# Global attention, channel gate, window attention and a grouped convolution gate

A Trainium2 kernel in Tile, and a series of changes to it. Each change is traced through the code, then its result is given.

The first phase loops over 2 images and 8 chunks of 512 tokens: TensorE projects queries, keys and values, which go to DRAM, while `Square` on ScalarE and the `norms` matmuls collect per-head norms. The largest norms set `flag`, which picks the arm without a softmax shift or the arm with one. Each arm walks 1024 slots of (image, chunk, head group, key block), issuing `scores` one slot ahead of `products`, and steps the generators of `stage` and `convolve` in between. `stage` applies the masked mix, the channel gate (`ca1`, `ca2`) and window attention, and `convolve` applies two banded 7x7 convolutions as a gate on the output. PSUM holds three two-bank `s` buffers and two one-bank `av` buffers; the framework adds the semaphores from tile accesses, and slots are reused once their earlier tile is released.

## The inputs

The reference program's inputs, by name, type and shape:

~~~text
x: float32 [2, 256, 64, 64]
L0_conv_mask: float32 [2, 1, 32, 32]
L0_conv_Wq: float32 [256, 256]
L0_conv_bq: float32 [256]
L0_conv_Wk: float32 [256, 256]
L0_conv_bk: float32 [256]
L0_conv_Wv: float32 [256, 256]
L0_conv_bv: float32 [256]
L0_conv_Wf: float32 [256, 512]
L0_conv_bf: float32 [256]
L1_conv_qkv_w: float32 [256, 768]
L1_conv_qkv_b: float32 [768]
L1_conv_out_w: float32 [256, 256]
L1_conv_out_b: float32 [256]
L1_conv_ca_w1: float32 [256, 64]
L1_conv_ca_b1: float32 [64]
L1_conv_ca_w2: float32 [64, 256]
L1_conv_ca_b2: float32 [256]
L1_conv_sa_w1: float32 [64, 4, 7, 7]
L1_conv_sa_b1: float32 [64]
L1_conv_bn1_g: float32 [64]
L1_conv_bn1_b: float32 [64]
L1_conv_bn1_m: float32 [64]
L1_conv_bn1_v: float32 [64]
L1_conv_sa_w2: float32 [256, 1, 7, 7]
L1_conv_sa_b2: float32 [256]
L1_conv_bn2_g: float32 [256]
L1_conv_bn2_b: float32 [256]
L1_conv_bn2_m: float32 [256]
L1_conv_bn2_v: float32 [256]
~~~

## The kernel

This version passes the check below.

~~~python
import math
from collections import deque
from contextlib import ExitStack
import concourse.bass as bass
import concourse.tile as tile
from concourse import mybir
from concourse.masks import make_identity
from concourse._compat import with_exitstack
F32 = mybir.dt.float32
I32 = mybir.dt.int32
AF = mybir.ActivationFunctionType
ALU = mybir.AluOpType
AX = mybir.AxisListType
PSUM = bass.MemoryType.PSUM
B, C, H, W = 2, 256, 64, 64
N = H * W
P = 128
KC = C // P
CH = 512
NCHUNK = N // CH
HEADS0, HD0 = 8, 32
NPAIR = HEADS0 // 2
HG = 4
NMB = N // P
PB = 4
NPIECE = NMB // PB
AHEAD = 2
HEADS1, HD1 = 4, 64
WS = 8
NW = W // WS
CR = 64
KS, PAD = 7, 3
WP = W + 2 * PAD
RB = 30
BLOCKS = ((0, 0, 24), (17, 24, 40), (34, 40, 64))
NG = C // 4
UG = 8
NU = NG // UG
UW = UG * KS
EPS = 1e-5
SCALE0 = 1.0 / math.sqrt(HD0)
SAFE = 60.0
@with_exitstack
def conv_seq_kernel(ctx: ExitStack, tc: tile.TileContext, a, out):
    nc = tc.nc
    const = ctx.enter_context(tc.tile_pool(name="const", bufs=1))
    dram = ctx.enter_context(tc.tile_pool(name="dram", bufs=1, space=bass.MemoryType.DRAM))
    ps = ctx.enter_context(tc.tile_pool(name="ps", bufs=3, space=PSUM))
    ps1 = ctx.enter_context(tc.tile_pool(name="ps1", bufs=2, space=PSUM))
    def psum2(name):
        return ps.tile([P, 2, CH], F32, tag="s", name=name)
    ident = const.tile([P, P], F32, name="ident")
    make_identity(nc, ident)
    ones = const.tile([P, P], F32, name="ones")
    nc.gpsimd.memset(ones, 1.0)
    headsum = const.tile([P, 32], F32, name="headsum")
    nc.gpsimd.memset(headsum, 0.0)
    for j in range(HG):
        nc.gpsimd.memset(headsum[32 * j : 32 * j + 32, j : j + 1], 1.0)
    def load(name, shape, src, eng, pool=const):
        t = pool.tile(shape, F32, name=name)
        eng.dma_start(t, src)
        return t
    xcs, ycs = [], []
    for u in range(2):
        t = const.tile([P, len(BLOCKS), UG, WP], F32, name=f"xc{u}")
        nc.gpsimd.memset(t, 0.0)
        nc.gpsimd.memset(t[0:1], 1.0)
        xcs.append(t)
        t = const.tile([P, 2, len(BLOCKS), WP], F32, name=f"yc{u}")
        nc.gpsimd.memset(t, 0.0)
        ycs.append(t)
    xo = const.tile([P, KC, WS, WP], F32, name="xo")
    nc.gpsimd.memset(xo, 0.0)
    pbd = []
    for u in range(2):
        t = const.tile([P, 8, P], F32, name=f"pbd{u}")
        nc.gpsimd.memset(t, 0.0)
        pbd.append(t)
    q_s = {
        (b, c): dram.tile([P, KC * CH], F32, name=f"qs_{b}_{c}")
        for b in range(B)
        for c in range(NCHUNK)
    }
    x_s = [dram.tile([H, C, WP], F32, name=f"xs_{b}") for b in range(B)]
    w1_s, w2_s = (dram.tile([NU, P, 32, UW], F32, name=f"w{i}s") for i in (1, 2))
    k_s, v_s = (
        {
            (b, g, p): dram.tile([P, PB * P], F32, name=f"{n}s_{b}_{g}_{p}")
            for b in range(B)
            for g in range(KC)
            for p in range(NPIECE)
        }
        for n in "kv"
    )
    nm = const.tile([P, B * NCHUNK], F32, name="nm")
    flag = const.tile([1, 1], I32, name="flag")
    with (
        tc.tile_pool(name="w0", bufs=1) as w0,
        tc.tile_pool(name="x0", bufs=3) as x0,
        tc.tile_pool(name="st0", bufs=2) as st0,
    ):
        def weight(n):
            return load(n, [P, KC, C], a[n].rearrange("(k p) o -> p k o", p=P), nc.scalar, w0)
        wq, wk, wv = weight("WqT"), weight("WkT"), weight("WvT")
        bias = {}
        for n in ("bq", "bk"):
            t = w0.tile([P, KC], F32, name=n)
            for g in range(KC):
                for j in range(HG):
                    h = HG * g + j
                    nc.scalar.dma_start(
                        t[32 * j : 32 * j + 32, g : g + 1], a[n][h % 2, :, h // 2 : h // 2 + 1]
                    )
            bias[n] = t
        for b in range(B):
            src = a["x"][b].rearrange("(k p) h w -> p k (h w)", p=P)
            for c in range(NCHUNK):
                x = x0.tile([P, KC, CH], F32, tag="x", name=f"x0_{b}_{c}")
                nc.sync.dma_start(x, src[:, :, c * CH : (c + 1) * CH])
                norms = ps1.tile([P, CH], F32, tag="av", name=f"nrm_{b}_{c}")
                for i, (n, w, eng) in enumerate((("q", wq, 0), ("k", wk, 1))):
                    s = psum2(f"{n}0_{b}_{c}")
                    for g in range(KC):
                        for kc in range(KC):
                            rhs = x[:, kc, :]
                            if n == "q":
                                rhs = rhs.rearrange("p (r w c) -> p w r c", r=WS, w=NW)
                            nc.tensor.matmul(
                                s[:, g, :],
                                w[:, kc, g * P : (g + 1) * P],
                                rhs,
                                start=(kc == 0),
                                stop=(kc == KC - 1),
                            )
                    t = st0.tile([P, KC, CH], F32, tag=n, name=f"{n}st_{b}_{c}")
                    sq = st0.tile([P, KC, CH], F32, tag="sq", name=f"{n}sq_{b}_{c}")
                    bt = bias["b" + n]
                    for g in range(KC):
                        nc.vector.tensor_scalar_add(t[:, g, :], s[:, g, :], bt[:, g : g + 1])
                        nc.scalar.activation(
                            sq[:, g, :], s[:, g, :], AF.Square, bias=bt[:, g : g + 1]
                        )
                    for g in range(KC):
                        r = 64 * i + 32 * g
                        nc.tensor.matmul(
                            norms[r : r + 32, :], headsum, sq[:, g, :], start=True, stop=True
                        )
                    if n == "q":
                        nc.sync.dma_start(q_s[b, c], t.rearrange("p g n -> p (g n)"))
                    else:
                        for g in range(KC):
                            nc.sync.dma_start(k_s[b, g, c], t[:, g, :])
                s = psum2(f"v0_{b}_{c}")
                sv = s.rearrange("p a (t o) -> p (a t) o", t=2)
                for m in range(4):
                    for kc in range(KC):
                        nc.tensor.matmul(
                            sv[:, m, :],
                            x[:, kc, m * P : (m + 1) * P],
                            wv[:, kc, :],
                            start=(kc == 0),
                            stop=(kc == KC - 1),
                        )
                v = st0.tile([P, KC, 4, P], F32, tag="v", name=f"vst_{b}_{c}")
                nc.scalar.copy(
                    v.rearrange("p g m d -> p m g d"),
                    sv.rearrange("p m (g d) -> p m g d", g=KC),
                )
                for g in range(KC):
                    nc.sync.dma_start(v_s[b, g, c], v[:, g].rearrange("p m d -> p (m d)"))
                i = b * NCHUNK + c
                nc.vector.tensor_reduce(nm[:, i : i + 1], norms, AX.X, ALU.max)
        top = w0.tile([P, 1], F32, name="top")
        nc.vector.tensor_reduce(top, nm, AX.X, ALU.max)
        row = psum2("toprow")
        nc.tensor.matmul(row[0:1, 0, 0:P], top, ident, start=True, stop=True)
        qk2 = w0.tile([1, 2], F32, name="qk2")
        nc.vector.tensor_reduce(
            qk2, row[0:1, 0, 0:P].rearrange("p (i r) -> p i r", i=2), AX.X, ALU.max
        )
        prod = w0.tile([1, 1], F32, name="prod")
        nc.vector.tensor_mul(prod, qk2[:, 0:1], qk2[:, 1:2])
        nc.vector.tensor_scalar(flag, prod, (SAFE / SCALE0) ** 2, None, ALU.is_le)
    wf = load("WfT", [P, 2 * KC, C], a["WfT"].rearrange("(k p) o -> p k o", p=P), nc.scalar)
    bv = load("bv", [P, KC], a["bv"], nc.scalar)
    bf = load("bf", [P, KC], a["bf"], nc.scalar)
    wqkv = load("qkv_w", [P, KC, 3 * C], a["qkv_w"].rearrange("(k p) o -> p k o", p=P), nc.scalar)
    bqkv = load("qkv_b", [P, 3 * KC], a["qkv_b"], nc.scalar)
    wo = load("out_w", [P, KC, C], a["out_w"].rearrange("(k p) o -> p k o", p=P), nc.scalar)
    bo = load("out_b", [P, KC], a["out_b"], nc.scalar)
    cw1 = load("ca_w1", [P, KC, CR], a["ca_w1"].rearrange("(k p) o -> p k o", p=P), nc.scalar)
    cb1 = load("ca_b1", [CR, 1], a["ca_b1"], nc.scalar)
    cw2 = load("ca_w2", [CR, C], a["ca_w2"], nc.scalar)
    cb2 = load("ca_b2", [P, KC], a["ca_b2"], nc.scalar)
    def batch_norm(name, t):
        g, beta, mean, var, cbias = (t[:, :, i] for i in range(5))
        sc, sh = (cwp.tile(list(g.shape), F32, name=name + i) for i in ("_sc", "_sh"))
        nc.vector.tensor_scalar_add(sc, var, EPS)
        nc.scalar.activation(sc, sc, AF.Sqrt)
        nc.vector.reciprocal(sc, sc)
        nc.vector.tensor_mul(sc, sc, g)
        nc.vector.tensor_sub(sh, cbias, mean)
        nc.vector.tensor_mul(sh, sh, sc)
        nc.vector.tensor_add(sh, sh, beta)
        return sc, sh
    cw = ExitStack()
    below = cw.enter_context(tc.tile_pool(name="below", bufs=1))
    below.tile([P, 25 * 1024], F32, name="room")
    cwp = cw.enter_context(tc.tile_pool(name="cw", bufs=1))
    rows = 32 + 4
    bn1 = cwp.tile([rows, NG, 5], F32, name="bn1")
    nc.gpsimd.dma_start(bn1, a["bn1"].rearrange("g s o -> (g s o)").partition_broadcast(rows))
    sc1, sh1 = batch_norm("bn1", bn1)
    raw1 = cwp.tile([rows, NG, KS], F32, name="raw1")
    m1 = cwp.tile([rows, NG, KS], F32, name="m1")
    nc.gpsimd.memset(m1, 0.0)
    src = a["sa_w1"].rearrange("(h g) k (y x) -> h k y g x", h=2, y=KS)
    for q in range(4):
        nc.gpsimd.dma_start(raw1[KS * q : KS * q + KS], src[q % 2, q // 2])
    nd = 4 * KS
    nc.vector.tensor_mul(
        m1[0:nd], raw1[0:nd], sc1[0:nd].unsqueeze(2).to_broadcast([nd, NG, KS])
    )
    nc.vector.tensor_copy(m1[32:33, :, PAD], sh1[32:33])
    hand = cwp.tile([1, NG, KS], F32, name="hand")
    nc.gpsimd.memset(hand, 0.0)
    nc.gpsimd.memset(hand[:, :, PAD : PAD + 1], 1.0)
    bn2 = cwp.tile([rows, 2, 16, 10], F32, name="bn2")
    nc.gpsimd.memset(bn2, 1.0)
    src = a["bn2"].rearrange("(h q j) s k -> h j q (s k)", h=2, j=4)
    for j in range(4):
        for h in range(2):
            nc.gpsimd.dma_start(
                bn2[KS * j : KS * j + KS, h], src[h, j].partition_broadcast(KS)
            )
            nc.gpsimd.dma_start(bn2[32 + j : 33 + j, h], src[h : h + 1, j])
    sc2, sh2 = batch_norm(
        "bn2", bn2.rearrange("p h q (s k) -> p (h q) s k", k=2)
    )
    raw2 = cwp.tile([rows, 16, 4, KS], F32, name="raw2")
    m2 = cwp.tile([rows, NU, 4, 2, KS], F32, name="m2")
    nc.gpsimd.memset(m2, 0.0)
    src = a["sa_w2"].rearrange("(h q j) k (y x) -> h k j y q x", h=2, j=4, y=KS)
    for i in range(4):
        for j in range(4):
            nc.gpsimd.dma_start(
                raw2[KS * j : KS * j + KS, :, i, :], src[i % 2, i // 2, j]
            )
    for i in range(4):
        h, k = i % 2, i // 2
        v = sc2.rearrange("p (h q) k -> p h q k", h=2)[:, h, :, k]
        nc.vector.tensor_mul(
            m2[0:nd, :, i],
            raw2[0:nd, :, i, :].rearrange("p (u q) x -> p u q x", q=2),
            v[0:nd].rearrange("p (u q) -> p u q", q=2).unsqueeze(3).to_broadcast(
                [nd, NU, 2, KS]
            ),
        )
        v = sh2.rearrange("p (h q) k -> p h q k", h=2)[:, h, :, k]
        nc.vector.tensor_copy(
            m2[32:36, :, i, :, PAD], v[32:36].rearrange("p (u q) -> p u q", q=2)
        )
    zero = cwp.tile([P, 32 * UW], F32, name="zero")
    nc.gpsimd.memset(zero, 0.0)
    for u in range(NU):
        for d in (w1_s, w2_s):
            nc.gpsimd.dma_start(d[u].rearrange("p m f -> p (m f)"), zero)
    r1_s = dram.tile([rows, NU, UW], F32, name="r1s")
    nc.gpsimd.dma_start(
        r1_s.rearrange("p u f -> p (u f)"), m1.rearrange("p g x -> p (g x)")
    )
    r2_s = dram.tile([rows, NU, UW], F32, name="r2s")
    nc.gpsimd.dma_start(
        r2_s.rearrange("p u f -> p (u f)"), m2.rearrange("p u i q x -> p (u i q x)")
    )
    h_s = dram.tile([1, NU, UW], F32, name="hs")
    nc.gpsimd.dma_start(
        h_s.rearrange("p u f -> p (u f)"), hand.rearrange("p g x -> p (g x)")
    )
    def spread(row, n):
        return row.rearrange("p u f -> u p f").to_broadcast([NU, n, UW])
    for d, m, sr, sq in ((w1_s, r1_s, 4, 1), (w2_s, r2_s, 1, 32)):
        band = d.rearrange("u p m f -> u (p m) f")
        for q in range(4):
            for dy in range(KS):
                r0, r1 = max(0, dy - PAD), min(RB, RB + dy - PAD)
                at0 = (sr * (1 + r0) + sq * q) * 32 + 1 + r0 - dy + PAD
                step = 32 * sr + 1
                nc.gpsimd.dma_start(
                    band[:, at0 : at0 + step * (r1 - r0 - 1) + 1 : step, :],
                    spread(m[KS * q + dy : KS * q + dy + 1], r1 - r0),
                )
            if d is w2_s or q == 0:
                at0 = 32 * sq * q
                nc.gpsimd.dma_start(
                    band[:, at0 + 1 : at0 + 1 + RB, :], spread(m[32 + q : 33 + q], RB)
                )
        if d is w1_s:
            nc.gpsimd.dma_start(band[:, 0:1, :], spread(h_s, 1))
    cw.close()
    nc.vector.tensor_scalar_mul(cb2, cb2, 0.5)
    s = psum2("bvf")
    for oc in range(KC):
        for kc in range(KC):
            nc.tensor.matmul(
                s[:, oc, 0:1],
                wf[:, KC + kc, oc * P : (oc + 1) * P],
                bv[:, kc : kc + 1],
                start=(kc == 0),
                stop=(kc == KC - 1),
            )
        nc.vector.tensor_add(bf[:, oc : oc + 1], s[:, oc, 0:1], bf[:, oc : oc + 1])
    for kc in range(KC):
        d = wf[:, kc, kc * P : (kc + 1) * P]
        nc.vector.tensor_sub(d, d, ident)
    def pipeline(arm, shifted, pools):
        kvp, qp, ep, fp, xpool, gp, wp, cp, wsp = pools
        slots = [
            (b, c, g, m)
            for b in range(B)
            for c in range(NCHUNK)
            for g in range(KC)
            for m in range(NMB)
        ]
        kts, vts, qts, xts, fts, mts = {}, {}, {}, {}, {}, {}
        es, acc, first = {}, {}, {}
        now = [0]
        later = deque()
        stages = deque()
        convs = deque()
        ahead = []
        def at(delay, action):
            later.append((now[0] + delay, action))
        def load_piece(n):
            if n * PB >= len(slots):
                return
            b, c, g, m = slots[n * PB]
            p = m // PB
            nm_ = f"{arm}_{b}_{c}_{g}_{p}"
            k = kvp.tile([P, PB * P], F32, tag="k", name=f"k{nm_}")
            nc.sync.dma_start(k, k_s[b, g, p])
            v = kvp.tile([P, PB, P], F32, tag="v", name=f"v{nm_}")
            nc.sync.dma_start(v, v_s[b, g, p].rearrange("p (m d) -> p m d", m=PB))
            kts[b, c, g, p], vts[b, c, g, p] = k, v
        def load_q(b, c):
            q = qp.tile([P, KC, CH], F32, tag="q", name=f"q{arm}_{b}_{c}")
            nc.sync.dma_start(q, q_s[b, c].rearrange("p (g n) -> p g n", g=KC))
            qts[b, c] = q
        def load_x(b, c):
            x = xpool.tile([P, KC, CH], F32, tag="x", name=f"x{arm}_{b}_{c}")
            src = a["x"][b].rearrange("(k p) h w -> p k (h w)", p=P)
            nc.sync.dma_start(x, src[:, :, c * CH : (c + 1) * CH])
            xts[b, c] = x
        def load_mask(b):
            h2 = H // 2
            mp = gp.tile([P, h2 + 2, h2 + 2], F32, tag="mp", name=f"mp{arm}_{b}")
            nc.sync.dma_start(mp[:, 1 : h2 + 1, 1 : h2 + 1], a["mask"][b].partition_broadcast(P))
            nc.gpsimd.tensor_copy(mp[:, 1 : h2 + 1, 0:1], mp[:, 1 : h2 + 1, 1:2])
            nc.gpsimd.tensor_copy(
                mp[:, 1 : h2 + 1, h2 + 1 : h2 + 2], mp[:, 1 : h2 + 1, h2 : h2 + 1]
            )
            nc.gpsimd.tensor_copy(mp[:, 0:1, :], mp[:, 1:2, :])
            nc.gpsimd.tensor_copy(mp[:, h2 + 1 : h2 + 2, :], mp[:, h2 : h2 + 1, :])
            mts[b] = mp
        def row_max(b, c, g):
            q = qts[b, c]
            mx = gp.tile([P, 4, HG, NCHUNK], F32, tag="mx", name=f"mx{arm}_{b}_{c}_{g}")
            for p in range(NPIECE):
                k = kvp.tile([P, PB * P], F32, tag="k", name=f"kx{arm}_{b}_{c}_{g}_{p}")
                nc.sync.dma_start(k, k_s[b, g, p])
                for nb in range(4):
                    for hh in range(2):
                        s = psum2(f"s1{arm}_{b}_{c}_{g}_{nb}_{p}_{hh}")
                        for h in range(2):
                            j = 2 * hh + h
                            r = slice(32 * j, 32 * j + 32)
                            nc.tensor.matmul(
                                s[:, h, :],
                                q[r, g, nb * P : (nb + 1) * P],
                                k[r, :],
                                start=True,
                                stop=True,
                            )
                        nc.vector.tensor_reduce(
                            mx[:, nb, 2 * hh : 2 * hh + 2, p], s, AX.X, ALU.max
                        )
            neg = gp.tile([P, 4, HG], F32, tag="neg", name=f"neg{arm}_{b}_{c}_{g}")
            nc.vector.tensor_reduce(neg, mx, AX.X, ALU.max, negate=True)
            rows = gp.tile([P, CH], F32, tag="rows", name=f"rows{arm}_{b}_{c}_{g}")
            for j in range(HG):
                s = psum2(f"sh{arm}_{b}_{c}_{g}_{j}")
                r = slice(32 * j, 32 * j + 1)
                for nb in range(4):
                    nc.tensor.matmul(
                        s[r, 0, nb * P : (nb + 1) * P],
                        neg[:, nb, j : j + 1],
                        ident,
                        start=True,
                        stop=True,
                    )
                nc.vector.tensor_copy(rows[r, :], s[r, 0, :])
            return rows
        shift = [None]
        def scores(i):
            b, c, g, m = slots[i]
            if shifted and m == 0:
                shift[0] = row_max(b, c, g)
            k, q = kts[b, c, g, m // PB], qts[b, c]
            cols = slice((m % PB) * P, (m % PB + 1) * P)
            tiles = [psum2(f"s{arm}_{i}_{hh}") for hh in range(2)]
            for j in range(HG):
                r = slice(32 * j, 32 * j + 32)
                o = tiles[j // 2][:, j % 2, :]
                nc.tensor.matmul(o, k[r, cols], q[r, g, :], start=True, stop=not shifted)
            if shifted:
                for j in range(HG):
                    r = slice(32 * j, 32 * j + 1)
                    o = tiles[j // 2][:, j % 2, :]
                    nc.tensor.matmul(o, ones[r, :], shift[0][r, :], start=False, stop=True)
            e = ep.tile([P, HG, CH], F32, tag="e", name=f"e{arm}_{i}")
            for hh in range(2):
                nc.scalar.activation(e[:, 2 * hh : 2 * hh + 2, :], tiles[hh], AF.Exp, scale=SCALE0)
            es[i] = e
        def products(i):
            b, c, g, m = slots[i]
            if m == 0:
                acc[0] = ps1.tile([P, CH], F32, tag="av", name=f"av{arm}_{i}")
                acc[1] = ep.tile([P, HG, CH], F32, tag="sum", name=f"sum{arm}_{i}", bufs=2)
            av, total = acc[0], acc[1]
            e, v = es[i], vts[b, c, g, m // PB]
            start, stop = m == 0, m == NMB - 1
            for j in range(HG):
                r = slice(32 * j, 32 * j + 32)
                nc.tensor.matmul(av[r, :], v[:, m % PB, r], e[:, j, :], start=start, stop=stop)
            if m > 0:
                nc.vector.tensor_add(total, first[0] if m == 1 else total, e)
            e = es.pop(i)
            if start:
                first[0] = e
            if stop:
                if g == 0:
                    fts[b, c] = fp.tile([P, KC, CH], F32, tag="f", name=f"f{arm}_{b}_{c}")
                f = fts[b, c]
                nc.scalar.copy(f[:, g, :], av)
                rd = fp.tile([P, CH], F32, tag="rd", name=f"rd{arm}_{i}")
                def denominators():
                    s = psum2(f"dn{arm}_{i}")
                    for j in range(HG):
                        r = slice(32 * j, 32 * j + 32)
                        nc.tensor.matmul(
                            s[r, 0, :], ones[:, 0:32], total[:, j, :], start=True, stop=True
                        )
                    nc.scalar.copy(rd, s[:, 0, :])
                def divide():
                    nc.vector.reciprocal(rd, rd)
                    nc.vector.tensor_mul(f[:, g, :], f[:, g, :], rd)
                at(2, denominators)
                at(3, divide)
        def mask(b, c):
            mp = mts[b]
            i0 = 4 * c + 1
            v = gp.tile([P, WS, H // 2 + 2], F32, tag="mv", name=f"mv{arm}_{b}_{c}")
            t = gp.tile([P, 2, WS, H // 2 + 2], F32, tag="mt", name=f"mt{arm}_{b}_{c}")
            t0 = t[:, 0, 0:4, :]
            nc.vector.tensor_scalar_mul(t0, mp[:, i0 : i0 + 4, :], 0.75)
            for o in range(2):
                nc.vector.scalar_tensor_tensor(
                    v[:, o : o + 7 : 2, :],
                    mp[:, i0 - 1 + 2 * o : i0 + 3 + 2 * o, :],
                    0.25,
                    t0,
                    ALU.mult,
                    ALU.add,
                )
            nc.vector.tensor_scalar_mul(t[:, 0], v, 0.75)
            nc.vector.tensor_scalar_mul(t[:, 1], v, 0.25)
            mc = gp.tile([P, CH], F32, tag="mc", name=f"mc{arm}_{b}_{c}")
            mw = mc.rearrange("p (w r c two) -> p two w r c", w=NW, r=WS, two=2)
            t4 = t.rearrange("p q r c -> p q c r")
            for o in range(2):
                for w in range(NW):
                    cc = slice(4 * w + 1, 4 * w + 5)
                    cn = slice(4 * w + 2 * o, 4 * w + 2 * o + 4)
                    nc.vector.tensor_add(
                        mw[:, o, w], t[:, 0, :, cc], t[:, 1, :, cn]
                    )
            return mc
        def stage(b, c):
            x, f = xts.pop((b, c)), fts.pop((b, c))
            if (b, c) == (B - 1, NCHUNK - 1):
                assert not convs
                ahead.append(convolve(b, conv_after[b, c]))
                next(ahead[0])
            tag = f"{arm}_{b}_{c}"
            mc = mask(b, c)
            yield
            s = psum2(f"hy{tag}")
            t = gp.tile([P, KC, CH], F32, tag="t", name=f"t{tag}")
            x1 = gp.tile([P, KC, CH], F32, tag="x1", name=f"x1{tag}")
            xw = [x[:, kc, :].rearrange("p (r w c) -> p w r c", r=WS, w=NW) for kc in range(KC)]
            for oc in range(KC):
                for kc in range(2 * KC):
                    nc.tensor.matmul(
                        s[:, oc, :],
                        wf[:, kc, oc * P : (oc + 1) * P],
                        xw[kc] if kc < KC else f[:, kc - KC, :],
                        start=(kc == 0),
                        stop=(kc == 2 * KC - 1),
                    )
            for oc in range(KC):
                nc.vector.scalar_tensor_tensor(
                    t[:, oc, :], s[:, oc, :], bf[:, oc : oc + 1], mc, ALU.add, ALU.mult
                )
                win = "p (w r c) -> p w r c"
                nc.vector.tensor_add(
                    x1[:, oc, :].rearrange(win, w=NW, r=WS),
                    t[:, oc, :].rearrange(win, w=NW, r=WS),
                    xw[oc],
                )
            nxt = (b, c + 1) if c + 1 < NCHUNK else (b + 1, 0)
            if nxt[0] < B:
                load_x(*nxt)
            yield
            s = psum2(f"ca1{tag}")
            for kc in range(KC):
                nc.tensor.matmul(
                    s[0:CR, 0, :], cw1[:, kc, :], x1[:, kc, :], start=(kc == 0), stop=(kc == KC - 1)
                )
            gt = gp.tile([CR, CH], F32, tag="g", name=f"g{tag}")
            nc.scalar.activation(gt, s[0:CR, 0, :], AF.Relu, bias=cb1)
            yield
            s = psum2(f"ca2{tag}")
            for oc in range(KC):
                nc.tensor.matmul(
                    s[:, oc, :], cw2[:, oc * P : (oc + 1) * P], gt, start=True, stop=True
                )
            t = gp.tile([P, KC, CH], F32, tag="t", name=f"sg{tag}")
            for oc in range(KC):
                nc.scalar.activation(
                    t[:, oc, :], s[:, oc, :], AF.Tanh, bias=cb2[:, oc : oc + 1], scale=0.5
                )
            nc.scalar.activation(t, t, AF.Copy, bias=0.5, scale=0.5)
            u = wp.tile([P, KC, CH], F32, tag="u", name=f"u{tag}")
            nc.vector.tensor_mul(u, x1, t)
            yield
            qk = wp.tile([P, 4, CH], F32, tag="qk", name=f"qk{tag}")
            for h in range(2):
                s = psum2(f"qk{tag}_{h}")
                for j in range(KC):
                    o = (2 * h + j) * P
                    for kc in range(KC):
                        nc.tensor.matmul(
                            s[:, j, :],
                            wqkv[:, kc, o : o + P],
                            u[:, kc, :],
                            start=(kc == 0),
                            stop=(kc == KC - 1),
                        )
                    n = 2 * h + j
                    nc.scalar.activation(
                        qk[:, n, :], s[:, j, :], AF.Identity, bias=bqkv[:, n : n + 1]
                    )
                yield
            v = wp.tile([P, 4, C], F32, tag="vw", name=f"vw{tag}")
            s = psum2(f"vw{tag}")
            sv = s.rearrange("p a (t o) -> p (a t) o", t=2)
            for t in range(4):
                for kc in range(KC):
                    nc.tensor.matmul(
                        sv[:, t, :],
                        u[:, kc, t * P : (t + 1) * P],
                        wqkv[:, kc, 2 * C : 3 * C],
                        start=(kc == 0),
                        stop=(kc == KC - 1),
                    )
            nc.scalar.copy(v, sv)
            yield
            s = psum2(f"sc{tag}")
            for hc in range(2):
                for t in range(4):
                    for w in range(2):
                        for h in range(2):
                            r = slice(64 * h, 64 * h + 64)
                            blk = 2 * t + hc
                            tok = slice(t * P + 64 * w, t * P + 64 * w + 64)
                            nc.tensor.matmul(
                                s[64 * w : 64 * w + 64, h, 64 * blk : 64 * blk + 64],
                                qk[r, hc, tok],
                                qk[r, 2 + hc, tok],
                                start=True,
                                stop=True,
                            )
            sb = s.rearrange("p u (n k) -> p (u n) k", k=64)
            mx = gp.tile([P, 16], F32, tag="mxw", name=f"mxw{tag}")
            nc.vector.tensor_reduce(mx, sb, AX.X, ALU.max)
            e = wp.tile([P, 16, 64], F32, tag="ew", name=f"ew{tag}")
            nc.vector.tensor_sub(e, sb, mx.unsqueeze(2).to_broadcast([P, 16, 64]))
            nc.scalar.activation(e, e, AF.Exp, scale=HD1**-0.5)
            yield
            rs = gp.tile([P, 16], F32, tag="rsw", name=f"rsw{tag}")
            nc.vector.tensor_reduce(rs, e, AX.X, ALU.add)
            nc.vector.reciprocal(rs, rs)
            for h in range(2):
                for w in range(2):
                    r = slice(64 * w, 64 * w + 64)
                    nc.vector.tensor_mul(
                        pbd[h][r, :, r],
                        e[r, 8 * h : 8 * h + 8, :],
                        rs[r, 8 * h : 8 * h + 8].unsqueeze(2).to_broadcast([64, 8, 64]),
                    )
            yield
            pt = wp.tile([P, 2, 8, P], F32, tag="qk", name=f"pt{tag}")
            for h in range(2):
                s = psum2(f"pt{tag}_{h}")
                st = s.rearrange("p a (n q) -> p (a n) q", q=P)
                for n in range(8):
                    nc.tensor.transpose(st[:, n, :], pbd[h][:, n, :], ident)
                nc.scalar.copy(pt[:, h], st)
                yield
            o = psum2(f"o{tag}")
            for hc in range(2):
                for t in range(4):
                    for h in range(2):
                        n = 2 * hc + h
                        nc.tensor.matmul(
                            o[64 * h : 64 * h + 64, hc, t * P : (t + 1) * P],
                            v[:, t, n * HD1 : (n + 1) * HD1],
                            pt[:, h, 2 * t + hc, :],
                            start=True,
                            stop=True,
                        )
            ot = wp.tile([P, KC, CH], F32, tag="ew", name=f"ot{tag}")
            for kc in range(KC):
                nc.scalar.activation(
                    ot[:, kc, :], o[:, kc, :], AF.Identity, bias=bqkv[:, 4 + kc : 5 + kc]
                )
            yield
            s = psum2(f"op{tag}")
            y = gp.tile([P, KC, CH], F32, tag="t", name=f"y{tag}")
            for oc in range(KC):
                for kc in range(KC):
                    nc.tensor.matmul(
                        s[:, oc, :],
                        wo[:, kc, oc * P : (oc + 1) * P],
                        ot[:, kc, :],
                        start=(kc == 0),
                        stop=(kc == KC - 1),
                    )
                nc.scalar.activation(y[:, oc, :], s[:, oc, :], AF.Identity, bias=bo[:, oc : oc + 1])
            yield
            for oc in range(KC):
                nc.vector.tensor_add(
                    xo[:, oc, :, PAD : PAD + W].rearrange("p r (w c) -> p w r c", c=WS),
                    y[:, oc, :].rearrange("p (w r c) -> p w r c", w=NW, r=WS),
                    u[:, oc, :].rearrange("p (w r c) -> p w r c", w=NW, r=WS),
                )
                nc.gpsimd.dma_start(
                    x_s[b][WS * c : WS * c + WS, oc * P : (oc + 1) * P, :].rearrange(
                        "r p w -> p r w"
                    ),
                    xo[:, oc],
                )
            if (b, c) in conv_after:
                convs.append(ahead.pop(0) if ahead else convolve(b, conv_after[b, c]))
        conv_after = {(b, NCHUNK - 1): (0, 1, 2) for b in range(B - 1)}
        conv_after[B - 1, 5] = (0, 1)
        conv_after[B - 1, NCHUNK - 1] = (2,)
        def convolve(b, blocks):
            nb = len(blocks)
            xs, w1s, w2s, ys = {}, {}, {}, {}
            dst = out[b].rearrange("(g i) r w -> i r g w", i=4)
            tag = f"{arm}_{b}_{blocks[0]}"
            def load_w(u):
                for ws, d, i in ((w1s, w1_s, 1), (w2s, w2_s, 2)):
                    t = wsp.tile([P, 32, UW], F32, tag="w", name=f"w{i}{tag}_{u}")
                    nc.sync.dma_start(t, d[u])
                    ws[u] = t
            def load_x(u):
                x = xs[u] = xcs[u % 2]
                for n, blk in enumerate(blocks):
                    r = BLOCKS[blk][0]
                    for q in range(4):
                        gs = slice(NG * q + UG * u, NG * q + UG * u + UG)
                        nc.sync.dma_start(x[4 + q : 4 + 4 * RB : 4, n], x_s[b][r : r + RB, gs, :])
            def conv1(u):
                if u >= NU:
                    return
                x, w = xs[u], w1s.pop(u).rearrange("p m (g d) -> p g d m", g=UG)
                s = psum2(f"c1{tag}_{u}")
                for q in range(2):
                    for d in range(KS):
                        for j in range(4):
                            nc.tensor.matmul(
                                s[32 * j : 32 * j + 32, q, 0 : nb * W],
                                w[:, 4 * q + j, d, :],
                                x[:, 0:nb, 4 * q + j, d : d + W],
                                start=(d == 0),
                                stop=(d == KS - 1),
                            )
                y = ys[u] = ycs[u % 2]
                nc.scalar.activation(
                    y[:, :, 0:nb, PAD : PAD + W],
                    s[:, :, 0 : nb * W].rearrange("p q (n x) -> p q n x", n=nb),
                    AF.Relu,
                )
            def conv2(u):
                y, w = ys.pop(u), w2s.pop(u).rearrange("p m (i q d) -> p q d (m i)", q=2, i=4)
                tiles = [psum2(f"c2{tag}_{u}_{hh}") for hh in range(2)]
                for q in range(2):
                    for d in range(KS):
                        for j in range(4):
                            r = slice(32 * j, 32 * j + 32)
                            nc.tensor.matmul(
                                tiles[j // 2][:, j % 2, q * nb * W : (q + 1) * nb * W],
                                w[r, q, d],
                                y[r, q, 0:nb, d : d + W],
                                start=(d == 0),
                                stop=(d == KS - 1),
                            )
                z = cp.tile([P, 2, 4, len(BLOCKS) * W], F32, tag="z", name=f"z{tag}_{u}")
                z = z[:, :, :, 0 : nb * W]
                for hh in range(2):
                    nc.scalar.activation(
                        z[:, :, 2 * hh : 2 * hh + 2, :],
                        tiles[hh][:, :, 0 : 2 * nb * W].rearrange("p j (q f) -> p q j f", q=2),
                        AF.Tanh,
                        scale=0.5,
                    )
                nc.scalar.activation(z, z, AF.Copy, bias=0.5, scale=0.5)
                return z
            def gate(u, z):
                x = xs.pop(u)
                z = z.rearrange("p q j (n x) -> p (q j) n x", n=nb)
                nc.vector.tensor_mul(
                    z, z, x[:, 0:nb, :, PAD : PAD + W].rearrange("p n g x -> p g n x")
                )
                for n, blk in enumerate(blocks):
                    x0, r0, r1 = BLOCKS[blk]
                    for i in range(4):
                        p0, p1 = (4 * (r + 1 - x0) + i for r in (r0, r1))
                        nc.gpsimd.dma_start(
                            dst[i, r0:r1, UG * u : UG * u + UG, :], z[p0 : p1 - 3 : 4, :, n, :]
                        )
            load_w(0)
            load_w(1)
            yield
            load_x(0)
            load_x(1)
            yield
            conv1(0)
            yield
            for u in range(NU):
                conv1(u + 1)
                yield
                z = conv2(u)
                yield
                gate(u, z)
                if u + 2 < NU:
                    load_w(u + 2)
                    load_x(u + 2)
                yield
        def run_convs():
            if convs and next(convs[0], convs) is convs:
                convs.popleft()
        def run_later():
            for _ in range(len(later)):
                due, action = later.popleft()
                if due <= now[0]:
                    action()
                else:
                    later.append((due, action))
        def run_stages():
            while stages:
                if next(stages[0], stages) is not stages:
                    return
                stages.popleft()
        load_q(0, 0)
        for n in range(AHEAD):
            load_piece(n)
        load_x(0, 0)
        load_mask(0)
        scores(0)
        for i, (b, c, g, m) in enumerate(slots):
            now[0] = i
            if m % PB == 0:
                load_piece(i // PB + AHEAD)
            if g == KC - 1 and m == 0:
                nxt = (b, c + 1) if c + 1 < NCHUNK else (b + 1, 0)
                if nxt[0] < B:
                    load_q(*nxt)
            if i + 1 < len(slots):
                scores(i + 1)
            products(i)
            if g == KC - 1 and m == NMB - 1:
                at(4, lambda b=b, c=c: stages.append(stage(b, c)))
                if c == NCHUNK - 1 and b + 1 < B:
                    at(32, lambda b=b: load_mask(b + 1))
            run_later()
            if i % 4 == 0:
                run_stages()
            if i % 4 == 2 or (i % 4 == 0 and (b, c) >= (B - 1, 6)):
                run_convs()
        while stages or convs or later:
            now[0] += 1
            run_later()
            run_stages()
            run_convs()
    def arm(name, shifted):
        with (
            tc.tile_pool(name=f"kv{name}", bufs=AHEAD + 1) as kvp,
            tc.tile_pool(name=f"q{name}", bufs=2) as qp,
            tc.tile_pool(name=f"e{name}", bufs=4) as ep,
            tc.tile_pool(name=f"f{name}", bufs=1) as fp,
            tc.tile_pool(name=f"x{name}", bufs=1) as xpool,
            tc.tile_pool(name=f"g{name}", bufs=1) as gp,
            tc.tile_pool(name=f"w{name}", bufs=1) as wp,
            tc.tile_pool(name=f"c{name}", bufs=2) as cp,
            tc.tile_pool(name=f"ws{name}", bufs=4) as wsp,
            tc.manual_schedule(),
        ):
            pipeline(name, shifted, (kvp, qp, ep, fp, xpool, gp, wp, cp, wsp))
    safe = nc.values_load(flag[0:1, 0:1], min_val=0, max_val=1)
    with tc.If(safe > 0) as cond:
        arm("a", False)
    with cond.Else():
        arm("b", True)
def _layout(inputs):
    import numpy as np
    t = {k: np.asarray(v) for k, v in inputs.items()}
    l0 = {k[len("L0_conv_") :]: v for k, v in t.items() if k.startswith("L0_conv_")}
    l1 = {k[len("L1_conv_") :]: v for k, v in t.items() if k.startswith("L1_conv_")}
    def cols(v):
        return v.reshape(-1, P).T
    def pairs(v):
        return v.reshape(NPAIR, 2, HD0).transpose(1, 2, 0)
    def shuffled(v):
        v = v.reshape((CR, 2, 2) + v.shape[1:])
        return np.moveaxis(v, (2, 0, 1), (0, 1, 2)).reshape((P, 2) + v.shape[3:])
    bn1 = np.stack([l1[n] for n in ("bn1_g", "bn1_b", "bn1_m", "bn1_v", "sa_b1")], 1)
    bn2 = np.stack([shuffled(l1[n]) for n in ("bn2_g", "bn2_b", "bn2_m", "bn2_v", "sa_b2")], 1)
    arrays = {
        "x": t["x"],
        "mask": l0["mask"][:, 0],
        "WqT": l0["Wq"].T,
        "WkT": l0["Wk"].T,
        "WvT": l0["Wv"].T,
        "WfT": l0["Wf"].T,
        "bq": pairs(l0["bq"]),
        "bk": pairs(l0["bk"]),
        "bv": cols(l0["bv"]),
        "bf": cols(l0["bf"]),
        "qkv_w": l1["qkv_w"],
        "qkv_b": cols(l1["qkv_b"]),
        "out_w": l1["out_w"],
        "out_b": cols(l1["out_b"]),
        "ca_w1": l1["ca_w1"],
        "ca_b1": l1["ca_b1"][:, None],
        "ca_w2": l1["ca_w2"],
        "ca_b2": cols(l1["ca_b2"]),
        "sa_w1": shuffled(l1["sa_w1"].reshape(C, KS * KS)),
        "sa_w2": shuffled(l1["sa_w2"].reshape(C, KS * KS)),
        "bn1": bn1[:, :, None],
        "bn2": bn2,
    }
    return {k: np.ascontiguousarray(v) for k, v in arrays.items()}
def kernel(**inputs):
    import concourse.bacc as bacc
    from concourse.bass_utils import run_bass_kernel_spmd
    arrays = _layout(inputs)
    nc = bacc.Bacc("TRN2", target_bir_lowering=False, num_devices=1)
    aps = {
        k: nc.dram_tensor(f"in_{k}_dram", v.shape, mybir.dt.from_np(v.dtype), kind="ExternalInput").ap()
        for k, v in arrays.items()
    }
    out = nc.dram_tensor("out_0_dram", (B, C, H, W), F32, kind="ExternalOutput").ap()
    with tile.TileContext(nc) as tc:
        conv_seq_kernel(tc, aps, out)
    r = run_bass_kernel_spmd(nc, [{f"in_{k}_dram": v for k, v in arrays.items()}], core_ids=[0])
    return r.results[0]["out_0_dram"]
~~~

## The check

Each version is built for the chip and then run in the instruction-level simulator with its race detector on. The run must end, and the outputs must be finite and agree with the reference within bounds. A version can fail by a data race (a PSUM bank conflict among them), a semaphore race, a deadlock, NaN or inf, wrong values, a read of memory that it has not written, or a refusal by the build. The simulator fills memory that was never written with NaN and refuses most reads of bytes that still belong to an earlier tile. Tile gives a tile its slot at its first write; tiles of one tag take their slots in the order in which the code first writes them, while other ready work may be reordered; a deadlock over slots is found when the kernel is built.

## Change 1, to the kernel above

~~~diff
--- before.py
+++ after.py
@@ -118,8 +118,8 @@
             for c in range(NCHUNK):
                 x = x0.tile([P, KC, CH], F32, tag="x", name=f"x0_{b}_{c}")
                 nc.sync.dma_start(x, src[:, :, c * CH : (c + 1) * CH])
-                norms = ps1.tile([P, CH], F32, tag="av", name=f"nrm_{b}_{c}")
-                for i, (n, w, eng) in enumerate((("q", wq, 0), ("k", wk, 1))):
+                sqs = []
+                for n, w in (("q", wq), ("k", wk)):
                     s = psum2(f"{n}0_{b}_{c}")
                     for g in range(KC):
                         for kc in range(KC):
@@ -141,11 +141,7 @@
                         nc.scalar.activation(
                             sq[:, g, :], s[:, g, :], AF.Square, bias=bt[:, g : g + 1]
                         )
-                    for g in range(KC):
-                        r = 64 * i + 32 * g
-                        nc.tensor.matmul(
-                            norms[r : r + 32, :], headsum, sq[:, g, :], start=True, stop=True
-                        )
+                    sqs += [sq[:, g, :] for g in range(KC)]
                     if n == "q":
                         nc.sync.dma_start(q_s[b, c], t.rearrange("p g n -> p (g n)"))
                     else:
@@ -162,6 +158,11 @@
                             start=(kc == 0),
                             stop=(kc == KC - 1),
                         )
+                norms = ps1.tile([P, CH], F32, tag="av", name=f"nrm_{b}_{c}")
+                for i, sq in enumerate(sqs):
+                    nc.tensor.matmul(
+                        norms[32 * i : 32 * i + 32, :], headsum, sq, start=True, stop=True
+                    )
                 v = st0.tile([P, KC, 4, P], F32, tag="v", name=f"vst_{b}_{c}")
                 nc.scalar.copy(
                     v.rearrange("p g m d -> p m g d"),
@@ -190,8 +191,11 @@
     wo = load("out_w", [P, KC, C], a["out_w"].rearrange("(k p) o -> p k o", p=P), nc.scalar)
     bo = load("out_b", [P, KC], a["out_b"], nc.scalar)
     cw1 = load("ca_w1", [P, KC, CR], a["ca_w1"].rearrange("(k p) o -> p k o", p=P), nc.scalar)
-    cb1 = load("ca_b1", [CR, 1], a["ca_b1"], nc.scalar)
-    cw2 = load("ca_w2", [CR, C], a["ca_w2"], nc.scalar)
+    cb1 = const.tile([P, 1], F32, name="ca_b1")
+    cw2 = const.tile([P, C], F32, name="ca_w2")
+    for h in range(2):
+        nc.scalar.dma_start(cb1[64 * h : 64 * h + 64], a["ca_b1"])
+        nc.scalar.dma_start(cw2[64 * h : 64 * h + 64], a["ca_w2"])
     cb2 = load("ca_b2", [P, KC], a["ca_b2"], nc.scalar)
     def batch_norm(name, t):
         g, beta, mean, var, cbias = (t[:, :, i] for i in range(5))
@@ -522,23 +526,40 @@
             if nxt[0] < B:
                 load_x(*nxt)
             yield
+            half = CH // 2
+            toks = [slice(half * h, half * h + half) for h in range(2)]
             s = psum2(f"ca1{tag}")
             for kc in range(KC):
-                nc.tensor.matmul(
-                    s[0:CR, 0, :], cw1[:, kc, :], x1[:, kc, :], start=(kc == 0), stop=(kc == KC - 1)
-                )
-            gt = gp.tile([CR, CH], F32, tag="g", name=f"g{tag}")
-            nc.scalar.activation(gt, s[0:CR, 0, :], AF.Relu, bias=cb1)
+                for h in range(2):
+                    nc.tensor.matmul(
+                        s[64 * h : 64 * h + 64, 0, 0:half],
+                        cw1[:, kc, :],
+                        x1[:, kc, toks[h]],
+                        start=(kc == 0),
+                        stop=(kc == KC - 1),
+                    )
+            gt = gp.tile([P, half], F32, tag="g", name=f"g{tag}")
+            nc.scalar.activation(gt, s[:, 0, 0:half], AF.Relu, bias=cb1)
             yield
             s = psum2(f"ca2{tag}")
             for oc in range(KC):
-                nc.tensor.matmul(
-                    s[:, oc, :], cw2[:, oc * P : (oc + 1) * P], gt, start=True, stop=True
-                )
+                for h in range(2):
+                    r = slice(64 * h, 64 * h + 64)
+                    nc.tensor.matmul(
+                        s[:, h, half * oc : half * oc + half],
+                        cw2[r, oc * P : (oc + 1) * P],
+                        gt[r, :],
+                        start=True,
+                        stop=True,
+                    )
             t = gp.tile([P, KC, CH], F32, tag="t", name=f"sg{tag}")
             for oc in range(KC):
                 nc.scalar.activation(
-                    t[:, oc, :], s[:, oc, :], AF.Tanh, bias=cb2[:, oc : oc + 1], scale=0.5
+                    t[:, oc, :].rearrange("p (h n) -> p h n", h=2),
+                    s[:, :, half * oc : half * oc + half],
+                    AF.Tanh,
+                    bias=cb2[:, oc : oc + 1],
+                    scale=0.5,
                 )
             nc.scalar.activation(t, t, AF.Copy, bias=0.5, scale=0.5)
             u = wp.tile([P, KC, CH], F32, tag="u", name=f"u{tag}")
~~~

The change moves the `norms` matmuls after the value projection, collecting `sq` views in `sqs`, and splits the `ca1`/`ca2` gate into two token halves on partition halves, with `cb1` and `cw2` loaded twice. Two things are to be checked: whether both `sq` tiles of a chunk keep their slots until the `norms` matmuls have read them, and whether the `Tanh` read of `s` matches the layout the `ca2` matmuls write.

Tag `sq` has the two buffers of `st0`, and a chunk writes two `sq` tiles, for "q" and for "k". `sqs` lists their views as q0, q1, k0, k1, so `norms[32 * i : 32 * i + 32, :]` keeps q on partitions 0 to 63 and k on 64 to 127. The next chunk's first `Square` takes the q slot after two `norms` matmuls have read it. Those matmuls need `headsum`, their own chunk's squares and an `av` buffer freed by an earlier `tensor_reduce`, and none of these needs a later `sq` tile, so no circle forms.

In `ca2`, index `h` of `s` selects the bank, so each bank is written from one row half only. Column `half * oc + n` of bank `h` holds block `oc` at token 256h + n, and `Tanh` stores it at that token of `t[:, oc, :]`. `cb1` and `cw2` are filled on both halves.

The two interleaved `ca1` groups share a bank on partitions 0-63 and 64-127. The Trainium skill, page "PSUM — Partial Sum Buffer", states that a starting matmul clears written bits only on the quadrants it writes, so neither group disturbs the other.

Verdict: it passes the check.

Result: the version passed the check.

## Change 2, on top of change 1

~~~diff
--- before.py
+++ after.py
@@ -134,7 +134,7 @@
                                 stop=(kc == KC - 1),
                             )
                     t = st0.tile([P, KC, CH], F32, tag=n, name=f"{n}st_{b}_{c}")
-                    sq = st0.tile([P, KC, CH], F32, tag="sq", name=f"{n}sq_{b}_{c}")
+                    sq = st0.tile([P, KC, CH], F32, tag="sq", name=f"{n}sq_{b}_{c}", bufs=4)
                     bt = bias["b" + n]
                     for g in range(KC):
                         nc.vector.tensor_scalar_add(t[:, g, :], s[:, g, :], bt[:, g : g + 1])
@@ -542,24 +542,19 @@
             nc.scalar.activation(gt, s[:, 0, 0:half], AF.Relu, bias=cb1)
             yield
             s = psum2(f"ca2{tag}")
-            for oc in range(KC):
-                for h in range(2):
-                    r = slice(64 * h, 64 * h + 64)
-                    nc.tensor.matmul(
-                        s[:, h, half * oc : half * oc + half],
-                        cw2[r, oc * P : (oc + 1) * P],
-                        gt[r, :],
-                        start=True,
-                        stop=True,
-                    )
+            for oc, h in ((0, 0), (1, 1), (1, 0), (0, 1)):
+                r = slice(64 * h, 64 * h + 64)
+                nc.tensor.matmul(
+                    s[:, oc, toks[h]],
+                    cw2[r, oc * P : (oc + 1) * P],
+                    gt[r, :],
+                    start=True,
+                    stop=True,
+                )
             t = gp.tile([P, KC, CH], F32, tag="t", name=f"sg{tag}")
             for oc in range(KC):
                 nc.scalar.activation(
-                    t[:, oc, :].rearrange("p (h n) -> p h n", h=2),
-                    s[:, :, half * oc : half * oc + half],
-                    AF.Tanh,
-                    bias=cb2[:, oc : oc + 1],
-                    scale=0.5,
+                    t[:, oc, :], s[:, oc, :], AF.Tanh, bias=cb2[:, oc : oc + 1], scale=0.5
                 )
             nc.scalar.activation(t, t, AF.Copy, bias=0.5, scale=0.5)
             u = wp.tile([P, KC, CH], F32, tag="u", name=f"u{tag}")
~~~

The change gives the `sq` tag four buffers and makes the `ca2` matmuls write `s[:, oc, toks[h]]` in a new order, read back as `s[:, oc, :]`. Two things are to be checked: whether matmuls from the two row halves of `cw2` never write the same PSUM bank at the same time, and whether the four writes fill each `s[:, oc, :]` with channel block `oc` in token order.

`s` has shape `[P, 2, CH]` in fp32, so each value of its middle index is one 2 KiB bank, and the matmuls now index it with `oc`. The row half follows `h`: `cw2[r, ...]` and `gt[r, :]` start at partition 0 or 64. In the order `((0, 0), (1, 1), (1, 0), (0, 1))`, the second matmul writes bank 1 from rows 64-127, and the third writes bank 1 from rows 0-63. Both cover all 128 output partitions. Their columns, `toks[1]` and `toks[0]`, are disjoint, and no wait stands between them.

The Trainium skill, page "PSUM — Partial Sum Buffer", says that different row tiles may not write one bank and quadrant at the same time, and that software must order them. Here 256 columns collide on the chip too. The fourth matmul likewise meets the first in bank 0, but the pair in bank 1 comes earlier.

The layout itself is right: `s[:, oc, 0:256]` comes from `h` = 0 and `s[:, oc, 256:512]` from `h` = 1, both with block `oc`. The race is at `s` of `ca2`.

Verdict: it fails with a data race.

Result: the version failed with a data race.

~~~text
PsumBankConflict: PSUM bank conflict (core 0): PE WRITE(ca2a_0_0_2531) and the earlier PE WRITE(ca2a_0_0_2531) both use PSUM bank 3, partitions 0-31, and nothing orders them: the earlier instruction is PE instruction #999 and engine PE is only synchronized with PE instructions through #985. PSUM collision: two Tensor Engine matmuls from different row tiles (stationary operands at SBUF partitions 64 and 0, tiling mode 64x128) write the same PSUM bank quadrant (partitions 0-127 and 0-127) without ordering. The PE array runs different row tiles of one tiling mode concurrently; on trn2 this is NRT error 1004 (PSUM_COLLISION) at 4 or more fp32 columns per matmul and silently wrong sums at 1-2 columns. Order the two with a semaphore wait, or put them on different banks. (neuron-cc's scheduler fences such pairs, in a pass concourse does not run; Tile serializes the accesses to each PSUM bank.)
[cut]
~~~

## Change 3, on top of change 1

This one passes the check and is taken as given; a later change starts from it.

~~~diff
--- before.py
+++ after.py
@@ -134,7 +134,7 @@
                                 stop=(kc == KC - 1),
                             )
                     t = st0.tile([P, KC, CH], F32, tag=n, name=f"{n}st_{b}_{c}")
-                    sq = st0.tile([P, KC, CH], F32, tag="sq", name=f"{n}sq_{b}_{c}")
+                    sq = st0.tile([P, KC, CH], F32, tag="sq", name=f"{n}sq_{b}_{c}", bufs=4)
                     bt = bias["b" + n]
                     for g in range(KC):
                         nc.vector.tensor_scalar_add(t[:, g, :], s[:, g, :], bt[:, g : g + 1])
~~~

## Change 4, on top of change 3

~~~diff
--- before.py
+++ after.py
@@ -191,11 +191,8 @@
     wo = load("out_w", [P, KC, C], a["out_w"].rearrange("(k p) o -> p k o", p=P), nc.scalar)
     bo = load("out_b", [P, KC], a["out_b"], nc.scalar)
     cw1 = load("ca_w1", [P, KC, CR], a["ca_w1"].rearrange("(k p) o -> p k o", p=P), nc.scalar)
-    cb1 = const.tile([P, 1], F32, name="ca_b1")
-    cw2 = const.tile([P, C], F32, name="ca_w2")
-    for h in range(2):
-        nc.scalar.dma_start(cb1[64 * h : 64 * h + 64], a["ca_b1"])
-        nc.scalar.dma_start(cw2[64 * h : 64 * h + 64], a["ca_w2"])
+    cb1 = load("ca_b1", [CR, 1], a["ca_b1"], nc.scalar)
+    cw2 = load("ca_w2", [CR, C], a["ca_w2"], nc.scalar)
     cb2 = load("ca_b2", [P, KC], a["ca_b2"], nc.scalar)
     def batch_norm(name, t):
         g, beta, mean, var, cbias = (t[:, :, i] for i in range(5))
~~~

The change loads `cb1` and `cw2` once each, as tiles of `CR` partitions, in place of 128-partition tiles filled twice, and leaves the split gate in `stage` as it is. Two things are to be checked: whether `cw2[r, oc * P : (oc + 1) * P]` lies inside the tile and matches `gt[r, :]` for both values of `h`, and whether `bias=cb1` covers every partition of `s[:, 0, 0:half]`.

`cw2` is loaded as `[CR, C]`, 64 partitions numbered 0 to 63. In the `ca2` loop `r = slice(64 * h, 64 * h + 64)`. For `h` = 0 it names rows 0-63 and matches `gt[0:64, :]`. For `h` = 1 it names rows 64-127, which the tile does not have, while `gt[64:128, :]` does exist. That is a fault of the second token half.

`cb1` is loaded as `[CR, 1]`, also 64 partitions. The line `nc.scalar.activation(gt, s[:, 0, 0:half], AF.Relu, bias=cb1)` reads all 128 partitions of `s`, because tokens 256-511 sit on partitions 64-127, and it writes `gt` of `[P, half]`. A bias pointer gives one value per partition, so 64 values face 128 lanes.

In `stage` the `Relu` stands before the `yield` that precedes `ca2`. `run_stages` steps the first generator at slots 68, 72 and 76, and the third step reaches the `Relu`, with `ca2` left for slot 80. The build therefore refuses the kernel at the bias, before any slice of `cw2` is taken.

Verdict: the build refuses it.

Result: the version was refused by the build.

~~~text
AssertionError: activation bias partition size mismatch: AP[0] has 64 partitions, AP[1] has 128 partitions
  line 840, in arm: pipeline(name, shifted, (kvp, qp, ep, fp, xpool, gp, wp, cp, wsp))
  line 819, in pipeline: run_stages()
  line 793, in run_stages: if next(stages[0], stages) is not stages:
  line 539, in stage: nc.scalar.activation(gt, s[:, 0, 0:half], AF.Relu, bias=cb1)
~~~

## Change 5, to the kernel above

~~~diff
--- before.py
+++ after.py
@@ -522,18 +522,30 @@
             if nxt[0] < B:
                 load_x(*nxt)
             yield
+            half = CH // 2
+            toks = [slice(half * h, half * h + half) for h in range(2)]
             s = psum2(f"ca1{tag}")
             for kc in range(KC):
+                for h in range(2):
+                    nc.tensor.matmul(
+                        s[64 * h : 64 * h + 64, 0, 0:half],
+                        cw1[:, kc, :],
+                        x1[:, kc, toks[h]],
+                        start=(kc == 0),
+                        stop=(kc == KC - 1),
+                    )
+            gt = gp.tile([P, half], F32, tag="g", name=f"g{tag}")
+            nc.scalar.activation(gt, s[:, 0, 0:half], AF.Relu, bias=cb1)
+            yield
+            s = psum2(f"ca2{tag}")
+            for oc, h in ((0, 0), (1, 1), (1, 0), (0, 1)):
+                r = slice(64 * h, 64 * h + 64)
                 nc.tensor.matmul(
-                    s[0:CR, 0, :], cw1[:, kc, :], x1[:, kc, :], start=(kc == 0), stop=(kc == KC - 1)
-                )
-            gt = gp.tile([CR, CH], F32, tag="g", name=f"g{tag}")
-            nc.scalar.activation(gt, s[0:CR, 0, :], AF.Relu, bias=cb1)
-            yield
-            s = psum2(f"ca2{tag}")
-            for oc in range(KC):
-                nc.tensor.matmul(
-                    s[:, oc, :], cw2[:, oc * P : (oc + 1) * P], gt, start=True, stop=True
+                    s[:, oc, toks[h]],
+                    cw2[r, oc * P : (oc + 1) * P],
+                    gt[r, :],
+                    start=True,
+                    stop=True,
                 )
             t = gp.tile([P, KC, CH], F32, tag="t", name=f"sg{tag}")
             for oc in range(KC):
~~~

The change splits the `ca1`/`ca2` gate into two token halves placed on partition halves of `s` and `gt`, and leaves the loads of `cb1` and `cw2` as they are. Two things are to be checked: whether `cb1` and `cw2` hold valid rows on all the partitions that the `Relu` and `cw2[r, ...]` use, and whether `ca2` matmuls from different row halves never write one PSUM bank together.

`cb1` is still `load("ca_b1", [CR, 1], ...)` and `cw2` still `load("ca_w2", [CR, C], ...)`, 64 partitions each. The new `Relu` reads `s[:, 0, 0:half]` and writes `gt` of `[P, half]`, 128 partitions each, with `bias=cb1`. Partitions 64-127, which carry tokens 256-511, have no bias value. `cw2[r, ...]` with `h` = 1 likewise names rows 64-127 that the tile lacks.

The `ca2` matmuls write `s[:, oc, toks[h]]`, so `oc` selects the bank and `h` the row half. In the listed order the second, (1, 1), and the third, (1, 0), write bank 1 from the two row halves with no wait between them. That is a further fault, but it belongs to execution.

The build traces `stage` step by step. The generator of chunk (0, 0) is advanced at slots 68, 72 and 76, and its third step contains the `ca1` matmuls and the `Relu`. The `ca2` loop lies after the next `yield`. The bias of 64 partitions against an input of 128 is met first, and the build refuses it there.

Verdict: the build refuses it.

Result: the version was refused by the build.

~~~text
AssertionError: activation bias partition size mismatch: AP[0] has 64 partitions, AP[1] has 128 partitions
  line 834, in arm: pipeline(name, shifted, (kvp, qp, ep, fp, xpool, gp, wp, cp, wsp))
  line 813, in pipeline: run_stages()
  line 787, in run_stages: if next(stages[0], stages) is not stages:
  line 538, in stage: nc.scalar.activation(gt, s[:, 0, 0:half], AF.Relu, bias=cb1)
~~~
